# A change to a kernel

A Trainium2 kernel in Tile for eight cores. Each change is traced through the code before it is run; then its result is given, and at the end why.

## The inputs

From the reference program:

~~~python
kernel_name = 'mk_decoder_preln_d1_seqx_r8_f31f26'
~~~

The reference program's inputs, by name, type and shape, before any split over the cores:

~~~text
x: bfloat16 [16, 128, 128]
ctx_512: bfloat16 [16, 128, 64]
L0_attn_A_log: bfloat16 [128, 16]
L0_attn_D_param: bfloat16 [128]
L0_attn_Wd: bfloat16 [128, 128]
L0_attn_bd: bfloat16 [128]
L0_attn_WB: bfloat16 [128, 16]
L0_attn_bB: bfloat16 [16]
L0_attn_WC: bfloat16 [128, 16]
L0_attn_bC: bfloat16 [16]
L0_attn_Wr: bfloat16 [128, 4]
L0_attn_br: bfloat16 [4]
L0_attn_up_w: bfloat16 [4, 128, 512]
L0_attn_up_b: bfloat16 [4, 512]
L0_attn_down_w: bfloat16 [4, 512, 128]
L0_attn_down_b: bfloat16 [4, 128]
L0_attn_ln_w: bfloat16 [128]
L0_attn_ln_b: bfloat16 [128]
L0_xattn_Wq: bfloat16 [128, 128]
L0_xattn_bq: bfloat16 [128]
L0_xattn_Wk: bfloat16 [64, 128]
L0_xattn_bk: bfloat16 [128]
L0_xattn_Wv: bfloat16 [64, 128]
L0_xattn_bv: bfloat16 [128]
L0_ffn_wg: bfloat16 [128, 8]
L0_ffn_fc1_w: bfloat16 [8, 512, 128]
L0_ffn_fc1_b: bfloat16 [8, 512]
L0_ffn_fc2_w: bfloat16 [8, 512, 128]
L0_ffn_fc2_b: bfloat16 [8, 128]
L0_ffn_ln_gamma: bfloat16 [128]
L0_ffn_ln_beta: bfloat16 [128]
~~~

## The kernel

This version passes the check below.

~~~python
import contextlib
import ml_dtypes
import numpy as np
from concourse import dve_ops, mybir
from concourse.kernels.custom_comms.mesh import tile_mesh_allgather_device
import concourse.bass as bass
F32 = mybir.dt.float32
BF = mybir.dt.bfloat16
F16 = mybir.dt.float16
I32 = mybir.dt.int32
U32 = mybir.dt.uint32
A = mybir.AluOpType
AF = mybir.ActivationFunctionType
X = mybir.AxisListType.X
ET = mybir.EngineType
CORES = ("core_a", "core_b", "hbm")
NB, T, D, S = 2, 128, 128, 16
E1, E2, C = 4, 8, 4
CAP = 640.0
WARM = 7
GROUPS = [list(range(8))]
def input_shard_spec():
    return {"x": (CORES, None, None), "ctx_512": (CORES, None, None)}
def kernel(tc, ins, outs):
    nc = tc.nc
    v, act, pool, pe, sp = nc.vector, nc.scalar, nc.gpsimd, nc.tensor, nc.sync
    def P(name):
        return ins[name].ap() if hasattr(ins[name], "ap") and callable(ins[name].ap) else ins[name][:]
    eye = np.eye(128)
    tri = np.triu(np.ones((128, 128)))
    c16 = np.concatenate([eye, tri, np.ones((128, 128)), np.eye(128, 1) @ np.ones((1, 128))], 1).astype(np.float16)
    c16_d = nc.inline_tensor(c16, "c16")
    cbf_d = nc.inline_tensor(eye.astype(ml_dtypes.bfloat16), "cbf")
    before = np.zeros((8, 128, 8), np.float32)
    for r in range(8):
        before[r, :, :r] = 1.0
    before_d = nc.inline_tensor(before, "before")
    iota_d = nc.inline_tensor(np.tile(np.arange(8, dtype=np.float32), (128, 1)), "iota8")
    with (
        tc.sbuf_pool(name="w", bufs=1) as w,
        tc.sbuf_pool(name="wk", bufs=2) as wk,
        tc.psum_pool(name="big", bufs=2) as pbig,
        tc.psum_pool(name="sm", bufs=4) as psm,
        contextlib.ExitStack() as in_order,
    ):
        def ordered():
            in_order.enter_context(tc.manual_schedule(engines={ET.PE, ET.Activation, ET.DVE, ET.Pool, ET.SP}))
        ordered()
        n_big = [0]
        def big(shape, dt=F32):
            n_big[0] += 1
            return pbig.tile(shape, dt, tag="big", name=f"big{n_big[0]}")
        def small(shape, dt=F32):
            n_big[0] += 1
            return psm.tile(shape, dt, tag="sm", name=f"sm{n_big[0]}")
        def load(name, shape, ap, eng, dt=BF):
            t = w.tile(shape, dt, name=name)
            eng.dma_start(out=t[:], in_=ap)
            return t
        def padded(name, shape):
            t = w.tile(shape, BF, name=name)
            v.memset(t[:], 0.0)
            return t
        def bc(ap, n=128):
            return ap[:].unsqueeze(0).to_broadcast([n, ap.shape[0]])
        warm = w.tile([128, 512], F16, name="warm")
        v.memset(warm[:], 0.0)
        eps5 = w.tile([128, 1], F32, name="eps5")
        v.memset(eps5[:], 1e-5)
        nc.scalar.preload_act_table_set("natural_log_exp_and_others")
        x_tok = [load(f"x_tok{b}", [T, D], P("x")[b], sp) for b in range(NB)]
        k16 = load("k16", [128, 512], c16_d[:, :], act, F16)
        alog = load("alog", [D, S], P("L0_attn_A_log")[:, :], act)
        bbc, wbc = padded("bbc", [128, 1]), padded("wbc", [D, 128])
        bd = load("bd", [D, 1], P("L0_attn_bd").unsqueeze(1), pool)
        pool.dma_start(out=bbc[0:S, :], in_=P("L0_attn_bB").unsqueeze(1))
        pool.dma_start(out=bbc[S : 2 * S, :], in_=P("L0_attn_bC").unsqueeze(1))
        wd = load("wd", [D, D], P("L0_attn_Wd")[:, :], sp)
        sp.dma_start(out=wbc[:, 0:S], in_=P("L0_attn_WB")[:, :])
        sp.dma_start(out=wbc[:, S : 2 * S], in_=P("L0_attn_WC")[:, :])
        upb, f1b = padded("upb", [128, 128]), padded("f1b", [128, 128])
        bvr = padded("bvr", [128, D])
        dnb, f2b = padded("dnb", [128, E1, D]), padded("f2b", [128, E2, D])
        dcol = load("dcol", [D, 1], P("L0_attn_D_param").unsqueeze(1), sp)
        dbc = load("dbc", [128, D], bc(P("L0_attn_D_param")), sp)
        kbf = load("kbf", [128, 128], cbf_d[:, :], sp)
        sp.dma_start(out=upb[:, 0:16].rearrange("p (e c) -> p e c", c=C), in_=P("L0_attn_up_b").rearrange("e (p c) -> p e c", c=C))
        wr = load("wr", [D, E1], P("L0_attn_Wr")[:, :], sp)
        brb = load("brb", [128, E1], bc(P("L0_attn_br")), sp)
        up = load("up", [D, E1, 512], P("L0_attn_up_w").rearrange("e d f -> d e f"), sp)
        dn = load("dn", [128, E1, C, D], P("L0_attn_down_w").rearrange("e (p c) d -> p e c d", c=C), sp)
        sp.dma_start(out=dnb[0:1, :, :], in_=P("L0_attn_down_b").unsqueeze(0))
        ctx = load("ctx", [128, NB, 64], P("ctx_512").rearrange("b k d -> k b d"), sp)
        wq = load("wq", [D, D], P("L0_xattn_Wq")[:, :], sp)
        wkk = load("wkk", [64, D], P("L0_xattn_Wk")[:, :], sp)
        wv = load("wv", [64, D], P("L0_xattn_Wv")[:, :], sp)
        bqc = load("bqc", [D, 1], P("L0_xattn_bq").unsqueeze(1), sp)
        bkc = load("bkc", [D, 1], P("L0_xattn_bk").unsqueeze(1), sp)
        sp.dma_start(out=bvr[0:1, :], in_=P("L0_xattn_bv").unsqueeze(0))
        lnw = load("lnw", [128, D], bc(P("L0_attn_ln_w")), sp)
        lnb = load("lnb", [128, D], bc(P("L0_attn_ln_b")), sp)
        fc1 = load("fc1", [128, E2, C, D], P("L0_ffn_fc1_w").rearrange("e (p c) d -> p e c d", c=C), sp)
        sp.dma_start(out=f1b[:, 0:32].rearrange("p (e c) -> p e c", c=C), in_=P("L0_ffn_fc1_b").rearrange("e (p c) -> p e c", c=C))
        fc2 = load("fc2", [128, E2, C, D], P("L0_ffn_fc2_w").rearrange("e (p c) d -> p e c d", c=C), sp)
        sp.dma_start(out=f2b[0:1, :, :], in_=P("L0_ffn_fc2_b").unsqueeze(0))
        wg = load("wg", [D, E2], P("L0_ffn_wg")[:, :], sp)
        gam = load("gam", [128, D], bc(P("L0_ffn_ln_gamma")), sp)
        bet = load("bet", [128, D], bc(P("L0_ffn_ln_beta")), sp)
        iota = load("iota", [128, 8], iota_d[:, :], sp, F32)
        id16, tri16, one16, sel0 = (k16[:, 128 * i : 128 * i + 128] for i in range(4))
        def mean_var(name, src):
            st = wk.tile([128, 6], F32, name=f"st_{name}")
            mv = wk.tile([128, 2], F32, name=f"mv_{name}")
            v.bn_stats(out=st[:], in_=src)
            v.bn_aggr(out=mv[:], in_=st[:])
            return mv
        def rstd_act(name, mv):
            rs = wk.tile([128, 1], F32, name=f"rs_{name}")
            act.activation(rs[:], mv[:, 1:2], AF.Ln, bias=eps5[:])
            act.activation(rs[:], rs[:], AF.Exp, scale=-0.5)
            return rs
        def rstd_pool(name, mv):
            ve = wk.tile([128, 1], F32, name=f"ve_{name}")
            rs = wk.tile([128, 1], F32, name=f"rs_{name}")
            v.tensor_scalar(out=ve[:], in0=mv[:, 1:2], scalar1=1e-5, scalar2=None, op0=A.add)
            pool.tensor_tensor(out=rs[:], in0=ve[:], in1=nhalf[:, 0:1], op=A.pow)
            return rs
        HS = 8
        def halves(name):
            return [[w.tile([128, HS, T], F16, name=f"{name}{b}{i}") for i in range(2)] for b in range(NB)]
        def per_batch(name, dt=F16):
            return [w.tile([128, 1, 128], dt, name=f"{name}{b}") for b in range(NB)]
        h, hc, aa, bt, csb, bsb = (halves(n) for n in ("h", "hc", "aa", "bt", "csb", "bsb"))
        xnT, dl, BT = per_batch("xnT"), per_batch("dl"), per_batch("BT")
        xn32, xnD, x0b, xnT32 = (per_batch(n, F32) for n in ("xn32", "xnD", "x0b", "xnTf"))
        lg = [w.tile([T, 8], F32, name=f"lg{b}") for b in range(NB)]
        sb16 = w.tile([128, NB, 128], F16, name="sb16")
        vaug = w.tile([128, NB, 132], F16, name="vaug")
        nhalf = w.tile([128, 1], F32, name="nhalf")
        econst = w.tile([128, 8], F32, name="econst")
        for b in range(NB):
            v.memset(lg[b][:], -1e30)
            for i in range(2):
                v.memset(aa[b][i][:, :, 0:1], 0.0)
        v.memset(sb16[:], 0.0)
        v.memset(vaug[:, :, 128:129], 1.0)
        v.memset(nhalf[:], -0.5)
        v.memset(econst[:], float(np.e))
        wp = big([128, 2, 512])
        for i in range(WARM):
            pe.matmul(wp[:, 0, :], warm[:, 0:128], warm[:], start=i == 0, stop=i == WARM - 1)
        expA = w.tile([D, S], F16, name="expA")
        dgA = [w.tile([128, HS, 128], F16, name=f"dgA{i}") for i in range(2)]
        eye32 = w.tile([128, 128], F32, name="eye32")
        pool.tensor_copy(eye32[:], id16)
        mvs, rss = [None] * NB, [None] * NB
        xn = [wk.tile([128, D], F16, name="xn") for b in range(NB)]
        def normed(out, b):
            v.tensor_scalar(out=out, in0=x_tok[b][:], scalar1=mvs[b][:, 0:1], scalar2=rss[b][:], op0=A.subtract, op1=A.mult)
        xT_p = [small([128, T], F16) for b in range(NB)]
        mvs[0] = mean_var("ln0", x_tok[0][:])
        rss[0] = rstd_act("ln0", mvs[0])
        act.activation(expA[:], alog[:], AF.Exp)
        for i in range(2):
            pool.tensor_tensor(out=dgA[i][:], in0=id16.unsqueeze(1).to_broadcast([128, HS, 128]),
                               in1=expA[:, HS * i : HS * i + HS].unsqueeze(2).to_broadcast([128, HS, 128]), op=A.mult)
        st1 = wk.tile([128, 6], F32, name="st_ln0")
        mvs[1] = wk.tile([128, 2], F32, name="mv_ln0")
        v.bn_stats(out=st1[:], in_=x_tok[1][:])
        normed(xn[0][:], 0)
        v.bn_aggr(out=mvs[1][:], in_=st1[:])
        rss[1] = rstd_act("ln0", mvs[1])
        pe.transpose(xT_p[0][:], xn[0][:], id16)
        normed(xn32[0][:, 0, :], 0)
        v.tensor_copy(xnT[0][:, 0, :], xT_p[0][:])
        normed(xn[1][:], 1)
        pe.transpose(xT_p[1][:], xn[1][:], id16)
        bd32 = w.tile([D, 1], F32, name="bd32")
        v.tensor_copy(bd32[:], bd[:])
        bbc32 = w.tile([128, 1], F32, name="bbc32")
        v.tensor_copy(bbc32[:], bbc[:])
        za = [wk.tile([128, T], F32, name="za") for b in range(NB)]
        zr = [wk.tile([128, T], F32, name="zr") for b in range(NB)]
        z = [None] * NB
        def project(b):
            z[b] = small([128, 2, T])
            pe.matmul(z[b][:, 0, :], wd[:], xnT[b][:, 0, :], start=True, stop=True)
            pe.matmul(z[b][:, 1, :], wbc[:], xnT[b][:, 0, :], start=True, stop=True)
        def softplus(b):
            act.activation(za[b][:], z[b][:, 0, :], AF.Abs, bias=bd32[:])
            act.activation(za[b][:], za[b][:], AF.Exp, scale=-1.0)
            act.activation(za[b][:], za[b][:], AF.Ln, bias=1.0)
        def positive(b):
            v.tensor_scalar(out=BT[b][:, 0, :], in0=z[b][:, 1, :], scalar1=bbc32[:], scalar2=None, op0=A.add)
            v.tensor_scalar(out=zr[b][:], in0=z[b][:, 0, :], scalar1=bd32[:], scalar2=0.0, op0=A.add, op1=A.max)
        def add_delta(b):
            v.tensor_tensor(out=dl[b][:, 0, :], in0=za[b][:], in1=zr[b][:], op=A.add)
        def spread(b, r0):
            p = big([128, HS, T])
            for j in range(HS):
                pe.matmul(p[:, j, :], id16[:, r0 + j : r0 + j + 1].to_broadcast([128, 128]), BT[b][:, 0, :], start=True, stop=True)
            return p
        def flat(t):
            return t[:].rearrange("p s t -> p (s t)")
        def over(t):
            return t[:].to_broadcast([128, HS, T])
        def front_a(b, i):
            p = big([128, HS, T])
            for j in range(HS):
                pe.matmul(p[:, j, :], dgA[i][:, j, :], dl[b][:, 0, :], start=True, stop=True)
            act.activation(aa[b][i][:, :, 1:T], p[:, :, 1:T], AF.Exp, scale=-1.0)
        def front_b(b, i):
            act.copy(bsb[b][i][:], spread(b, HS * i)[:])
        def front_u(b, i, eng, src=None):
            eng.tensor_tensor(out=bt[b][i][:], in0=(src or bsb[b][i])[:], in1=over(dl[b]), op=A.mult)
        def front_clip(b, i):
            v.tensor_scalar(out=bt[b][i][:], in0=bt[b][i][:], scalar1=2.0, scalar2=-2.0, op0=A.min, op1=A.max)
        def front_x(b, i, eng):
            eng.tensor_tensor(out=bt[b][i][:], in0=bt[b][i][:], in1=over(xnT[b]), op=A.mult)
        def front_c(b, i):
            act.copy(csb[b][i][:], spread(b, S + HS * i)[:])
        def scan_half(b, i):
            v.tensor_tensor_scan(out=flat(h[b][i]), data0=flat(aa[b][i]), data1=flat(bt[b][i]), initial=0.0, op0=A.mult, op1=A.add)
        def gram(b, i, g):
            for j in range(HS):
                pe.matmul(g[:], h[b][i][:, j, :], h[b][i][:, j, :], start=i == 0 and j == 0, stop=i == 1 and j == HS - 1)
        def read_out(b, i, eng):
            eng.tensor_tensor(out=hc[b][i][:], in0=h[b][i][:], in1=csb[b][i][:], op=A.mult)
        def clip_flags(b, g):
            junk = wk.tile([128, 128], F32, name="gjunk")
            dg = wk.tile([128, 1], F32, name="gdiag")
            v.custom_op(dve_ops.TENSOR_TENSOR_REDUCE_MULT_MAX, out=junk[:], in0=g[:], in1=id16, s0=0.0, s1=1.0, accum_out=dg[:])
            fl = wk.tile([128, 1], F16, name="gflag")
            v.tensor_scalar(out=fl[:], in0=dg[:], scalar1=9900.0, scalar2=None, op0=A.is_ge)
            cp = small([128, 1])
            pe.matmul(cp[:], one16, fl[:], start=True, stop=True)
            return cp
        def clip_count(cp):
            ci = wk.tile([1, 1], I32, name="gcnt")
            v.tensor_copy(ci[:], cp[0:1, :])
            return v.value_load(ci[0:1, 0:1])
        ssT = [w.tile([128, T], F16, name=f"ssT{b}") for b in range(NB)]
        ssT32 = [w.tile([128, T], F32, name=f"ssTf{b}") for b in range(NB)]
        ss = [w.tile([T, D], F32, name=f"ss{b}") for b in range(NB)]
        def sum_T(b, i, yT):
            for j in range(HS):
                pe.matmul(yT[:], id16, hc[b][i][:, j, :], start=i == 0 and j == 0, stop=i == 1 and j == HS - 1)
        def state_tok(b):
            y = small([T, 128])
            for s in range(S):
                pe.matmul(y[:], hc[b][s // HS][:, s % HS, :], id16, start=s == 0, stop=s == S - 1)
            v.tensor_tensor(out=ss[b][:], in0=xnD[b][:, 0, :], in1=y[:], op=A.add)
        def state_T(b, out, yT):
            v.scalar_tensor_tensor(out=out[b][:], in0=xnT32[b][:, 0, :], scalar=dcol32[:], in1=yT[:], op0=A.mult, op1=A.add)
        redo_y = w.tile([128, 2, T], F32, name="redo_y")
        def clip_redo(b):
            with tc.tile_critical(name=f"redo{b}"):
                for i in range(2):
                    hh, ai, bi = h[b][i], aa[b][i], bt[b][i]
                    v.tensor_scalar(out=hh[:, :, 0:1], in0=bi[:, :, 0:1], scalar1=100.0, scalar2=-100.0, op0=A.min, op1=A.max)
                    v.drain()
                    with v.Fori(1, T) as t:
                        now, before_t = bass.ds(t, 1), bass.ds(t - 1, 1)
                        v.tensor_tensor(out=hh[:, :, now], in0=ai[:, :, now], in1=hh[:, :, before_t], op=A.mult)
                        v.drain()
                        v.tensor_tensor(out=hh[:, :, now], in0=hh[:, :, now], in1=bi[:, :, now], op=A.add)
                        v.drain()
                        v.tensor_scalar(out=hh[:, :, now], in0=hh[:, :, now], scalar1=100.0, scalar2=-100.0, op0=A.min, op1=A.max)
                        v.drain()
                    read_out(b, i, v)
                v.drain()
                for i in range(2):
                    v.reduce_sum(out=redo_y[:, i, :], in_=hc[b][i][:].rearrange("p s t -> p t s"), axis=X)
                v.drain()
                v.tensor_tensor(out=redo_y[:, 0, :], in0=redo_y[:, 0, :], in1=redo_y[:, 1, :], op=A.add)
                v.drain()
                v.scalar_tensor_tensor(out=ssT32[b][:], in0=xnT32[b][:, 0, :], scalar=dcol32[:], in1=redo_y[:, 0, :], op0=A.mult, op1=A.add)
                v.drain()
                v.tensor_copy(ssT[b][:], ssT32[b][:])
        upbT = w.tile([128, 128], BF, name="upbT")
        f1bT = w.tile([128, 128], BF, name="f1bT")
        f1T = w.tile([128, E2, C, 128], BF, name="f1T")
        m16 = w.tile([128, NB, 128], F16, name="m16")
        ctxT = w.tile([64, NB, 128], BF, name="ctxT")
        wqT = w.tile([128, 128], BF, name="wqT")
        kT = w.tile([128, NB, 128], F16, name="kT")
        bk32 = w.tile([D, 1], F32, name="bk32")
        def prep_att1():
            tp = small([128, 4, 128], BF)
            for b in range(NB):
                pe.transpose(tp[:64, b, :], ctx[:, b, :], kbf[:])
            pe.transpose(tp[:, 2, :], wq[:], kbf[:])
            act.copy(ctxT[:], tp[:64, 0:NB, :])
            act.copy(wqT[:], tp[:, 2, :])
        def prep_att2():
            kp = small([128, NB, 128])
            pe.matmul(kp[:].rearrange("p b k -> p (b k)"), wkk[:], ctxT[:].rearrange("p b k -> p (b k)"), start=True, stop=True)
            act.activation(kT[:], kp[:], AF.Identity, bias=bk32[:])
            vp = small([128, NB, 128])
            for b in range(NB):
                pe.matmul(vp[:, b, :], ctxT[:, b, :], wv[:], start=True, stop=False)
                pe.matmul(vp[:, b, :], sel0, bvr[:], start=False, stop=True)
            act.copy(vaug[:, :, 0:128], vp[:])
        def prep_att3():
            mp = small([128, NB, 128])
            pe.matmul(mp[:].rearrange("p b k -> p (b k)"), wqT[:], kT[:].rearrange("p b k -> p (b k)"), start=True, stop=True)
            act.copy(m16[:], mp[:])
            sp_ = small([1, NB, 128])
            pe.matmul(sp_[:].rearrange("p b k -> p (b k)"), bqc[:], kT[:].rearrange("p b k -> p (b k)"), start=True, stop=True)
            act.copy(sb16[0:1, :, :], sp_[:])
        def prep_up():
            tp = small([128, 128], BF)
            pe.transpose(tp[:], upb[:], kbf[:])
            act.copy(upbT[:], tp[:])
        def prep_f1b():
            tp = small([128, 128], BF)
            pe.transpose(tp[:], f1b[:], kbf[:])
            act.copy(f1bT[:], tp[:])
        def prep_f1(q):
            p = small([128, 8, 128], BF)
            for j in range(8):
                e, c = divmod(8 * q + j, C)
                pe.transpose(p[:, j, :], fc1[:, e, c, :], kbf[:])
            act.copy(f1T[:, 2 * q : 2 * q + 2, :, :].rearrange("p e c h -> p (e c) h"), p[:])
        def hidden(wT, bT, xT, e0, name):
            p = big([128, 2, C, T])
            for i in range(2):
                e = e0 + i
                pe.matmul(p[:, i, :, :], bT[:], kbf[:, e * C : e * C + C].unsqueeze(2).to_broadcast([128, C, T]), start=True, stop=False)
                for c in range(C):
                    pe.matmul(p[:, i, c, :], wT(e, c), xT[:], start=False, stop=c == C - 1)
            hid = wk.tile([128, 2, C, T], F16, name=name)
            act.activation(hid[:], p[:], AF.Silu)
            return hid
        st = [dict() for _ in range(NB)]
        def moe_route_a(b):
            q = st[b]
            lp = small([T, E1])
            pe.matmul(lp[:], ssT32[b][:], wr32[:], start=True, stop=True)
            v.tensor_tensor(out=lg[b][:, 0:E1], in0=lp[:], in1=brb[:], op=A.add)
            m8 = wk.tile([T, 8], F32, name="m8")
            ix = wk.tile([T, 8], U32, name="ix")
            v.max(out=m8[:], in_=lg[b][:])
            v.max_index(ix[:], m8[:], lg[b][:])
            nd = wk.tile([T, E1], F32, name="nd")
            v.tensor_scalar(out=nd[:], in0=lg[b][:, 0:E1], scalar1=m8[:, 0:1], scalar2=None, op0=A.subtract)
            q["pr"] = wk.tile([T, E1], F32, name="pr")
            pool.tensor_tensor(out=q["pr"][:], in0=econst[:, 0:E1], in1=nd[:], op=A.pow)
            q["ixf"] = wk.tile([T, 1], F32, name="ixf")
            v.tensor_copy(q["ixf"][:], ix[:, 0:1])
        def moe_route_b(b):
            q = st[b]
            sm = wk.tile([T, 1], F32, name="smx")
            v.reduce_sum(out=sm[:], in_=q["pr"][:], axis=X)
            v.reciprocal(sm[:], sm[:])
            q["g"] = wk.tile([T, E1], F32, name="g1")
            v.tensor_scalar(out=q["g"][:], in0=iota[:, 0:E1], scalar1=q["ixf"][:], scalar2=sm[:], op0=A.is_equal, op1=A.mult)
        def moe_up(b, k):
            st[b][f"hid{k}"] = hidden(lambda e, c: up[:, e, c::C], upbT, ssT[b], 2 * k, "hid")
        def moe_down(b, k):
            q = st[b]
            if k == 0:
                q["yo"] = small([T, E1, D])
                pe.matmul(q["yo"][:], sel0, dnb[:], start=True, stop=False)
                q["acc"] = ss[b]
            for e in (2 * k, 2 * k + 1):
                for c in range(C):
                    pe.matmul(q["yo"][:, e, :], q[f"hid{k}"][:, e % 2, c, :], dn[:, e, c, :], start=False, stop=e == E1 - 1 and c == C - 1)
        def moe_add(b, e):
            q = st[b]
            nacc = wk.tile([T, D], F32, name=f"acc{e % 2}")
            v.scalar_tensor_tensor(out=nacc[:], in0=q["yo"][:, e, :], scalar=q["g"][:, e : e + 1], in1=q["acc"][:], op0=A.mult, op1=A.add)
            q["acc"] = nacc
        def ln_a(b, name, src):
            q = st[b]
            q["mv"] = mean_var(name, src)
            q["rs"] = rstd_pool(name, q["mv"])
        def scaled(b, wgt):
            q = st[b]
            q["t"] = wk.tile([T, D], F32, name="lt")
            v.scalar_tensor_tensor(out=q["t"][:], in0=q["acc"][:], scalar=q["mv"][:, 0:1], in1=wgt[:], op0=A.subtract, op1=A.mult)
        def ln1_a(b):
            ln_a(b, "ln1", st[b]["acc"][:])
            scaled(b, lnw)
        def ln1_b(b):
            q = st[b]
            q["x1"] = wk.tile([T, D], F32, name="x1")
            v.scalar_tensor_tensor(out=q["x1"][:], in0=q["t"][:], scalar=q["rs"][:], in1=x0b[b][:, 0, :], op0=A.mult, op1=A.add)
            ln_a(b, "ln2", q["x1"][:])
        def normalize(b, name, src):
            q = st[b]
            q["n"] = wk.tile([T, D], F16, name=f"n_{name}")
            v.tensor_scalar(out=q["n"][:], in0=src[:], scalar1=q["mv"][:, 0:1], scalar2=q["rs"][:], op0=A.subtract, op1=A.mult)
            q["nTp"] = small([128, T], F16)
            pe.transpose(q["nTp"][:], q["n"][:], id16)
        def flip(b, name):
            q = st[b]
            q["nT"] = wk.tile([128, T], F16, name=f"nT_{name}")
            v.tensor_copy(q["nT"][:], q["nTp"][:])
        def scores(b):
            q = st[b]
            s = q["s"] = small([T, 128])
            sT = q["sT"] = small([128, T])
            pe.matmul(s[:], sel0, sb16[:, b, :], start=True, stop=False)
            pe.matmul(s[:], q["nT"][:], m16[:, b, :], start=False, stop=True)
            pe.matmul(sT[:], sb16[:, b, :], sel0, start=True, stop=False)
            pe.matmul(sT[:], m16[:, b, :], q["nT"][:], start=False, stop=False)
        def probs(b):
            q = st[b]
            mx = wk.tile([T, 1], F32, name="mx")
            v.reduce_max(out=mx[:], in_=q["s"][:], axis=X)
            dm = wk.tile([T, T], F16, name="dm")
            v.tensor_scalar(out=dm[:], in0=id16, scalar1=mx[:], scalar2=-1.0, op0=A.mult, op1=A.mult)
            pe.matmul(q["sT"][:], one16, dm[:], start=False, stop=True)
            pT = wk.tile([128, T], F16, name="pT")
            act.activation(pT[:], q["sT"][:], AF.Exp)
            q["o"] = small([T, 132])
            pe.matmul(q["o"][:, 0:129], pT[:], vaug[:, b, 0:129], start=True, stop=True)
        def attended(b):
            q = st[b]
            rc = wk.tile([T, 1], F32, name="rc")
            v.reciprocal(rc[:], q["o"][:, 128:129])
            q["x2"] = wk.tile([T, D], F32, name="x2")
            v.scalar_tensor_tensor(out=q["x2"][:], in0=q["o"][:, 0:128], scalar=rc[:], in1=q["x1"][:], op0=A.mult, op1=A.add)
            ln_a(b, "ln3", q["x2"][:])
            q["x2b"] = wk.tile([T, D], F32, name="x2b")
            pool.tensor_tensor(out=q["x2b"][:], in0=q["x2"][:], in1=bet[:], op=A.add)
        mk = w.tile([T, NB, 16], F16, name="mk")
        gt = w.tile([T, NB, 16], F32, name="gt")
        def route2_a(b):
            q = st[b]
            lp = small([T, E2])
            pe.matmul(lp[:], q["nT"][:], wg[:], start=True, stop=True)
            l8 = wk.tile([T, 8], F32, name="l8")
            v.tensor_copy(l8[:], lp[:])
            m8 = wk.tile([T, 8], F32, name="m82")
            ix = wk.tile([T, 8], U32, name="ix2")
            v.max(out=m8[:], in_=l8[:])
            v.max_index(ix[:], m8[:], l8[:])
            d = wk.tile([T, 1], F32, name="d2")
            v.tensor_tensor(out=d[:], in0=m8[:, 1:2], in1=m8[:, 0:1], op=A.subtract)
            q["r"] = wk.tile([T, 1], F32, name="r2")
            pool.tensor_tensor(out=q["r"][:], in0=econst[:, 0:1], in1=d[:], op=A.pow)
            ixf = wk.tile([T, 2], F32, name="ixf2")
            v.tensor_copy(ixf[:], ix[:, 0:2])
            for k in range(2):
                v.tensor_scalar(out=mk[:, b, 8 * k : 8 * k + 8], in0=iota[:], scalar1=ixf[:, k : k + 1], scalar2=None, op0=A.is_equal)
        def route2_b(b):
            q = st[b]
            g = wk.tile([T, 2], F32, name="gg2")
            v.tensor_scalar(out=g[:, 0:1], in0=q["r"][:], scalar1=1.0, scalar2=None, op0=A.add)
            v.reciprocal(g[:, 0:1], g[:, 0:1])
            v.tensor_tensor(out=g[:, 1:2], in0=g[:, 0:1], in1=q["r"][:], op=A.mult)
            for k in range(2):
                v.tensor_scalar(out=gt[:, b, 8 * k : 8 * k + 8], in0=mk[:, b, 8 * k : 8 * k + 8], scalar1=g[:, k : k + 1], scalar2=None, op0=A.mult)
        def ffn_bias(b, sizes):
            q = st[b]
            q["slot"] = [(i, k) for i, n in enumerate(sizes) for k in range(n)]
            q["yo"] = [small([T, n, D]) for n in sizes]
            for i, n in enumerate(sizes):
                e = q["slot"].index((i, 0))
                pe.matmul(q["yo"][i][:], sel0, f2b[:, e : e + n, :], start=True, stop=False)
        def ffn_up(b, k):
            st[b][f"hid{k}"] = hidden(lambda e, c: f1T[:, e, c, :], f1bT, st[b]["nT"], 2 * k, "hid2")
        def ffn_down(b, k):
            q = st[b]
            for e in (2 * k, 2 * k + 1):
                i, m = q["slot"][e]
                for c in range(C):
                    pe.matmul(q["yo"][i][:, m, :], q[f"hid{k}"][:, e % 2, c, :], fc2[:, e, c, :], start=False, stop=(i, m + 1) not in q["slot"] and c == C - 1)
        cnt_all = w.tile([128, 8, 16], F32, name="cnt_all")
        gfin = w.tile([T, NB, 8], F32, name="gfin")
        cum = w.tile([128, 2, 16], F32, name="cum")
        def count():
            ct = small([128, 3, 16])
            pe.matmul(ct[:, 2, :], one16, mk[:, 0, :], start=True, stop=False)
            pe.matmul(ct[:, 2, :], one16, mk[:, 1, :], start=False, stop=True)
            mine = w.tile([128, 16], F32, name="cnt_mine")
            v.tensor_copy(mine[:], ct[:, 2, :])
            tile_mesh_allgather_device(tc, cnt_all[:], mine[:], "R p f -> S p R f", replica_groups=GROUPS)
            pe.matmul(ct[:, 0, :], tri16, mk[:, 0, :], start=True, stop=True)
            pe.matmul(ct[:, 1, :], one16, mk[:, 0, :], start=True, stop=False)
            pe.matmul(ct[:, 1, :], tri16, mk[:, 1, :], start=False, stop=True)
            return ct
        def capacity(ct):
            v.tensor_copy(cum[:], ct[:, 0:2, :])
            pm = w.tile([128, 8, 16], F32, name="pm")
            v.tensor_tensor(out=pm[:], in0=cnt_all[:], in1=bef[:].unsqueeze(2).to_broadcast([128, 8, 16]), op=A.mult)
            base = w.tile([128, 16], F32, name="base")
            v.reduce_sum(out=base[:], in_=pm[:].rearrange("p r j -> p j r"), axis=X)
            tot = w.tile([128, 8], F32, name="tot")
            v.reduce_sum(out=tot[:], in_=cnt_all[:, :, 0:8].rearrange("p r j -> p j r"), axis=X)
            v.tensor_tensor(out=base[:, 8:16], in0=base[:, 8:16], in1=tot[:], op=A.add)
            v.tensor_tensor(out=cum[:], in0=cum[:], in1=base[:].unsqueeze(1).to_broadcast([128, 2, 16]), op=A.add)
            v.scalar_tensor_tensor(out=cum[:], in0=cum[:], scalar=CAP + 0.5, in1=gt[:], op0=A.is_le, op1=A.mult)
            v.tensor_tensor(out=gfin[:], in0=cum[:, :, 0:8], in1=cum[:, :, 8:16], op=A.add)
        def ffn_add(b, e):
            q = st[b]
            if e == 0:
                q["part"] = [q["n"], None]
            i, m = q["slot"][e]
            nacc = wk.tile([T, D], F32, name=f"facc{e % 4}")
            y, g, old = q["yo"][i][:, m, :], gfin[:, b, e : e + 1], q["part"][e % 2]
            if old is None:
                v.tensor_scalar(out=nacc[:], in0=y, scalar1=g, scalar2=None, op0=A.mult)
            else:
                v.scalar_tensor_tensor(out=nacc[:], in0=y, scalar=g, in1=old[:], op0=A.mult, op1=A.add)
            q["part"][e % 2] = nacc
        def ln4_a(b):
            q = st[b]
            q["acc"] = wk.tile([T, D], F32, name="facc")
            v.tensor_tensor(out=q["acc"][:], in0=q["part"][0][:], in1=q["part"][1][:], op=A.add)
            ln_a(b, "ln4", q["acc"][:])
            scaled(b, gam)
        def send(b):
            q = st[b]
            o = w.tile([T, D], BF, name=f"o{b}")
            v.scalar_tensor_tensor(out=o[:], in0=q["t"][:], scalar=q["rs"][:], in1=q["x2b"][:], op0=A.mult, op1=A.add)
            ev = w.tile([T, 8, D], BF, name=f"ev{b}")
            tile_mesh_allgather_device(tc, ev[:], o[:], "R p f -> S p R f", replica_groups=GROUPS)
            sp.dma_start(out=outs[0].rearrange("(r b) t d -> b t r d", b=NB)[b], in_=ev[:])
        project(0)
        softplus(0)
        positive(0)
        v.tensor_copy(xnT[1][:, 0, :], xT_p[1][:])
        project(1)
        b00 = spread(0, 0)
        positive(1)
        softplus(1)
        front_b(0, 1)
        normed(xn32[1][:, 0, :], 1)
        add_delta(0)
        front_u(0, 0, v, b00)
        add_delta(1)
        front_a(0, 0)
        front_a(0, 1)
        dcol32 = w.tile([D, 1], F32, name="dcol32")
        pool.tensor_copy(dcol32[:], dcol[:])
        for b in range(NB):
            pool.tensor_tensor(out=xnD[b][:, 0, :], in0=xn32[b][:, 0, :], in1=dbc[:], op=A.mult)
        wr32 = w.tile([128, E1], F32, name="wr32")
        pool.tensor_copy(wr32[:], wr[:])
        front_clip(0, 0)
        front_x(0, 0, v)
        front_u(0, 1, v)
        front_clip(0, 1)
        front_x(0, 1, pool)
        scan_half(0, 0)
        front_b(1, 0)
        front_b(1, 1)
        front_u(1, 1, pool)
        x32_p = small([128, NB, T])
        for b in range(NB):
            pe.transpose(x32_p[:, b, :], xn32[b][:, 0, :], eye32[:])
        front_c(0, 0)
        for b in range(NB):
            act.copy(xnT32[b][:, 0, :], x32_p[:, b, :])
        front_u(1, 0, v)
        front_clip(1, 0)
        front_x(1, 0, pool)
        read_out(0, 0, v)
        scan_half(0, 1)
        front_c(0, 1)
        g = small([T, T])
        gram(0, 0, g)
        front_a(1, 0)
        yT = small([128, T])
        sum_T(0, 0, yT)
        front_a(1, 1)
        prep_up()
        front_c(1, 0)
        read_out(0, 1, v)
        front_clip(1, 1)
        front_x(1, 1, pool)
        pool.tensor_copy(bk32[:], bkc[:])
        for b in range(NB):
            pool.tensor_tensor(out=x0b[b][:, 0, :], in0=x_tok[b][:], in1=lnb[:], op=A.add)
        gram(0, 1, g)
        sum_T(0, 1, yT)
        cp = clip_flags(0, g)
        state_T(0, ssT, yT)
        flag = clip_count(cp)
        state_T(0, ssT32, yT)
        front_c(1, 1)
        prep_att1()
        in_order.close()
        with tc.If(flag > 0):
            clip_redo(0)
        ordered()
        scan_half(1, 0)
        moe_up(0, 0)
        moe_up(0, 1)
        moe_route_a(0)
        prep_att2()
        read_out(1, 0, pool)
        scan_half(1, 1)
        state_tok(0)
        g = small([T, T])
        gram(1, 0, g)
        prep_att3()
        moe_down(0, 0)
        moe_down(0, 1)
        prep_f1b()
        prep_f1(0)
        yT = small([128, T])
        sum_T(1, 0, yT)
        prep_f1(1)
        read_out(1, 1, v)
        moe_route_b(0)
        gram(1, 1, g)
        sum_T(1, 1, yT)
        cp = clip_flags(1, g)
        moe_add(0, 0)
        state_T(1, ssT, yT)
        flag = clip_count(cp)
        moe_add(0, 1)
        state_T(1, ssT32, yT)
        pid = pool.partition_id()
        bef = w.tile([128, 8], F32, name="bef")
        pool.dma_start(out=bef[:], in_=before_d[bass.ds(pid, 1), :, :].rearrange("o p r -> (o p) r"))
        in_order.close()
        with tc.If(flag > 0):
            clip_redo(1)
        ordered()
        moe_add(0, 2)
        moe_up(1, 0)
        moe_add(0, 3)
        moe_up(1, 1)
        prep_f1(2)
        prep_f1(3)
        ln1_a(0)
        moe_route_a(1)
        state_tok(1)
        moe_down(1, 0)
        ln1_b(0)
        moe_route_b(1)
        moe_down(1, 1)
        normalize(0, "ln2", st[0]["x1"])
        flip(0, "ln2")
        scores(0)
        moe_add(1, 0)
        moe_add(1, 1)
        probs(0)
        moe_add(1, 2)
        moe_add(1, 3)
        attended(0)
        ln1_a(1)
        normalize(0, "ln3", st[0]["x2"])
        ln1_b(1)
        flip(0, "ln3")
        route2_a(0)
        ffn_bias(0, (4, 4))
        ffn_up(0, 0)
        normalize(1, "ln2", st[1]["x1"])
        flip(1, "ln2")
        ffn_up(0, 1)
        scores(1)
        route2_b(0)
        ffn_down(0, 0)
        probs(1)
        ffn_up(0, 2)
        ffn_down(0, 1)
        attended(1)
        ffn_up(0, 3)
        ffn_down(0, 2)
        normalize(1, "ln3", st[1]["x2"])
        flip(1, "ln3")
        route2_a(1)
        ct = count()
        ffn_down(0, 3)
        ffn_up(1, 0)
        route2_b(1)
        ffn_up(1, 1)
        capacity(ct)
        ffn_bias(1, (4, 2, 2))
        ffn_down(1, 0)
        ffn_up(1, 2)
        for e in range(E2):
            ffn_add(0, e)
        ffn_down(1, 1)
        ffn_up(1, 3)
        ln4_a(0)
        for e in range(4):
            ffn_add(1, e)
        send(0)
        ffn_down(1, 2)
        ffn_add(1, 4)
        ffn_add(1, 5)
        ffn_down(1, 3)
        ffn_add(1, 6)
        ffn_add(1, 7)
        ln4_a(1)
        send(1)
~~~

## The check

Each version is built for the chip and then run in the instruction-level simulator with its race detector on. The run must end, and the outputs must be finite and agree with the reference within bounds. A version can fail by a data race, a semaphore race, a deadlock, NaN or inf, wrong values, a read of memory that it has not written, or a refusal by the build. The simulator fills memory that was never written with NaN and refuses most reads of bytes that still belong to an earlier tile. Tile gives a tile its slot at its first write; tiles of one tag take their slots in the order in which the code first writes them, while other ready work may be reordered; a deadlock over slots is found when the kernel is built.

## Change 1, to the kernel above

~~~diff
--- before.py
+++ after.py
@@ -1,4 +1,3 @@
-import contextlib
 import ml_dtypes
 import numpy as np
 from concourse import dve_ops, mybir
@@ -41,11 +40,8 @@
         tc.sbuf_pool(name="wk", bufs=2) as wk,
         tc.psum_pool(name="big", bufs=2) as pbig,
         tc.psum_pool(name="sm", bufs=4) as psm,
-        contextlib.ExitStack() as in_order,
+        tc.manual_schedule(engines={ET.PE, ET.Activation, ET.DVE, ET.Pool, ET.SP}),
     ):
-        def ordered():
-            in_order.enter_context(tc.manual_schedule(engines={ET.PE, ET.Activation, ET.DVE, ET.Pool, ET.SP}))
-        ordered()
         n_big = [0]
         def big(shape, dt=F32):
             n_big[0] += 1
@@ -120,12 +116,13 @@
             act.activation(rs[:], rs[:], AF.Exp, scale=-0.5)
             return rs
         def rstd_pool(name, mv):
+            rs = wk.tile([128, 1], F32, name=f"rs_{name}")
             ve = wk.tile([128, 1], F32, name=f"ve_{name}")
-            rs = wk.tile([128, 1], F32, name=f"rs_{name}")
             v.tensor_scalar(out=ve[:], in0=mv[:, 1:2], scalar1=1e-5, scalar2=None, op0=A.add)
-            pool.tensor_tensor(out=rs[:], in0=ve[:], in1=nhalf[:, 0:1], op=A.pow)
+            pool.tensor_tensor(out=rs[:], in0=ve[:], in1=nhalf[:], op=A.pow)
             return rs
         HS = 8
+        st = [dict() for _ in range(NB)]
         def halves(name):
             return [[w.tile([128, HS, T], F16, name=f"{name}{b}{i}") for i in range(2)] for b in range(NB)]
         def per_batch(name, dt=F16):
@@ -137,6 +134,7 @@
         sb16 = w.tile([128, NB, 128], F16, name="sb16")
         vaug = w.tile([128, NB, 132], F16, name="vaug")
         nhalf = w.tile([128, 1], F32, name="nhalf")
+        v.memset(nhalf[:], -0.5)
         econst = w.tile([128, 8], F32, name="econst")
         for b in range(NB):
             v.memset(lg[b][:], -1e30)
@@ -144,7 +142,6 @@
                 v.memset(aa[b][i][:, :, 0:1], 0.0)
         v.memset(sb16[:], 0.0)
         v.memset(vaug[:, :, 128:129], 1.0)
-        v.memset(nhalf[:], -0.5)
         v.memset(econst[:], float(np.e))
         wp = big([128, 2, 512])
         for i in range(WARM):
@@ -174,7 +171,6 @@
         normed(xn32[0][:, 0, :], 0)
         v.tensor_copy(xnT[0][:, 0, :], xT_p[0][:])
         normed(xn[1][:], 1)
-        pe.transpose(xT_p[1][:], xn[1][:], id16)
         bd32 = w.tile([D, 1], F32, name="bd32")
         v.tensor_copy(bd32[:], bd[:])
         bbc32 = w.tile([128, 1], F32, name="bbc32")
@@ -190,6 +186,9 @@
             act.activation(za[b][:], z[b][:, 0, :], AF.Abs, bias=bd32[:])
             act.activation(za[b][:], za[b][:], AF.Exp, scale=-1.0)
             act.activation(za[b][:], za[b][:], AF.Ln, bias=1.0)
+        def positive_act(b):
+            act.activation(BT[b][:, 0, :], z[b][:, 1, :], AF.Identity, bias=bbc32[:])
+            act.activation(zr[b][:], z[b][:, 0, :], AF.Relu, bias=bd32[:])
         def positive(b):
             v.tensor_scalar(out=BT[b][:, 0, :], in0=z[b][:, 1, :], scalar1=bbc32[:], scalar2=None, op0=A.add)
             v.tensor_scalar(out=zr[b][:], in0=z[b][:, 0, :], scalar1=bd32[:], scalar2=0.0, op0=A.add, op1=A.max)
@@ -245,16 +244,19 @@
         def sum_T(b, i, yT):
             for j in range(HS):
                 pe.matmul(yT[:], id16, hc[b][i][:, j, :], start=i == 0 and j == 0, stop=i == 1 and j == HS - 1)
-        def state_tok(b):
-            y = small([T, 128])
+        def sum_tok(b):
+            y = st[b]["y"] = small([T, 128])
             for s in range(S):
                 pe.matmul(y[:], hc[b][s // HS][:, s % HS, :], id16, start=s == 0, stop=s == S - 1)
-            v.tensor_tensor(out=ss[b][:], in0=xnD[b][:, 0, :], in1=y[:], op=A.add)
+        def state_tok(b):
+            v.tensor_tensor(out=ss[b][:], in0=xnD[b][:, 0, :], in1=st[b]["y"][:], op=A.add)
         def state_T(b, out, yT):
             v.scalar_tensor_tensor(out=out[b][:], in0=xnT32[b][:, 0, :], scalar=dcol32[:], in1=yT[:], op0=A.mult, op1=A.add)
         redo_y = w.tile([128, 2, T], F32, name="redo_y")
         def clip_redo(b):
-            with tc.tile_critical(name=f"redo{b}"):
+            redone = tc.alloc_semaphore(f"redone{b}")
+            used = [redo_y, dcol32, ssT[b], ssT32[b], xnT32[b]] + [q[b][i] for q in (h, hc, aa, bt, csb) for i in range(2)]
+            with tc.tile_critical(name=f"redo{b}", done={(redone, 1): used}):
                 for i in range(2):
                     hh, ai, bi = h[b][i], aa[b][i], bt[b][i]
                     v.tensor_scalar(out=hh[:, :, 0:1], in0=bi[:, :, 0:1], scalar1=100.0, scalar2=-100.0, op0=A.min, op1=A.max)
@@ -276,7 +278,7 @@
                 v.drain()
                 v.scalar_tensor_tensor(out=ssT32[b][:], in0=xnT32[b][:, 0, :], scalar=dcol32[:], in1=redo_y[:, 0, :], op0=A.mult, op1=A.add)
                 v.drain()
-                v.tensor_copy(ssT[b][:], ssT32[b][:])
+                v.tensor_copy(ssT[b][:], ssT32[b][:]).then_inc(redone, 1)
         upbT = w.tile([128, 128], BF, name="upbT")
         f1bT = w.tile([128, 128], BF, name="f1bT")
         f1T = w.tile([128, E2, C, 128], BF, name="f1T")
@@ -332,12 +334,12 @@
             hid = wk.tile([128, 2, C, T], F16, name=name)
             act.activation(hid[:], p[:], AF.Silu)
             return hid
-        st = [dict() for _ in range(NB)]
+        def moe_logits(b):
+            lp = st[b]["lp"] = small([T, E1])
+            pe.matmul(lp[:], ssT32[b][:], wr32[:], start=True, stop=True)
         def moe_route_a(b):
             q = st[b]
-            lp = small([T, E1])
-            pe.matmul(lp[:], ssT32[b][:], wr32[:], start=True, stop=True)
-            v.tensor_tensor(out=lg[b][:, 0:E1], in0=lp[:], in1=brb[:], op=A.add)
+            v.tensor_tensor(out=lg[b][:, 0:E1], in0=q["lp"][:], in1=brb[:], op=A.add)
             m8 = wk.tile([T, 8], F32, name="m8")
             ix = wk.tile([T, 8], U32, name="ix")
             v.max(out=m8[:], in_=lg[b][:])
@@ -371,22 +373,22 @@
             nacc = wk.tile([T, D], F32, name=f"acc{e % 2}")
             v.scalar_tensor_tensor(out=nacc[:], in0=q["yo"][:, e, :], scalar=q["g"][:, e : e + 1], in1=q["acc"][:], op0=A.mult, op1=A.add)
             q["acc"] = nacc
-        def ln_a(b, name, src):
+        def ln_a(b, name, src, rstd):
             q = st[b]
             q["mv"] = mean_var(name, src)
-            q["rs"] = rstd_pool(name, q["mv"])
+            q["rs"] = rstd(name, q["mv"])
         def scaled(b, wgt):
             q = st[b]
             q["t"] = wk.tile([T, D], F32, name="lt")
             v.scalar_tensor_tensor(out=q["t"][:], in0=q["acc"][:], scalar=q["mv"][:, 0:1], in1=wgt[:], op0=A.subtract, op1=A.mult)
-        def ln1_a(b):
-            ln_a(b, "ln1", st[b]["acc"][:])
+        def ln1_a(b, rstd=rstd_pool):
+            ln_a(b, "ln1", st[b]["acc"][:], rstd)
             scaled(b, lnw)
-        def ln1_b(b):
+        def ln1_b(b, rstd=rstd_pool):
             q = st[b]
             q["x1"] = wk.tile([T, D], F32, name="x1")
             v.scalar_tensor_tensor(out=q["x1"][:], in0=q["t"][:], scalar=q["rs"][:], in1=x0b[b][:, 0, :], op0=A.mult, op1=A.add)
-            ln_a(b, "ln2", q["x1"][:])
+            ln_a(b, "ln2", q["x1"][:], rstd)
         def normalize(b, name, src):
             q = st[b]
             q["n"] = wk.tile([T, D], F16, name=f"n_{name}")
@@ -422,7 +424,7 @@
             v.reciprocal(rc[:], q["o"][:, 128:129])
             q["x2"] = wk.tile([T, D], F32, name="x2")
             v.scalar_tensor_tensor(out=q["x2"][:], in0=q["o"][:, 0:128], scalar=rc[:], in1=q["x1"][:], op0=A.mult, op1=A.add)
-            ln_a(b, "ln3", q["x2"][:])
+            ln_a(b, "ln3", q["x2"][:], rstd_pool)
             q["x2b"] = wk.tile([T, D], F32, name="x2b")
             pool.tensor_tensor(out=q["x2b"][:], in0=q["x2"][:], in1=bet[:], op=A.add)
         mk = w.tile([T, NB, 16], F16, name="mk")
@@ -510,7 +512,7 @@
             q = st[b]
             q["acc"] = wk.tile([T, D], F32, name="facc")
             v.tensor_tensor(out=q["acc"][:], in0=q["part"][0][:], in1=q["part"][1][:], op=A.add)
-            ln_a(b, "ln4", q["acc"][:])
+            ln_a(b, "ln4", q["acc"][:], rstd_pool)
             scaled(b, gam)
         def send(b):
             q = st[b]
@@ -520,47 +522,48 @@
             tile_mesh_allgather_device(tc, ev[:], o[:], "R p f -> S p R f", replica_groups=GROUPS)
             sp.dma_start(out=outs[0].rearrange("(r b) t d -> b t r d", b=NB)[b], in_=ev[:])
         project(0)
+        pe.transpose(xT_p[1][:], xn[1][:], id16)
         softplus(0)
         positive(0)
         v.tensor_copy(xnT[1][:, 0, :], xT_p[1][:])
+        b00 = spread(0, 0)
         project(1)
-        b00 = spread(0, 0)
-        positive(1)
-        softplus(1)
-        front_b(0, 1)
-        normed(xn32[1][:, 0, :], 1)
+        positive_act(1)
         add_delta(0)
         front_u(0, 0, v, b00)
-        add_delta(1)
+        front_b(0, 1)
         front_a(0, 0)
+        front_clip(0, 0)
+        softplus(1)
         front_a(0, 1)
         dcol32 = w.tile([D, 1], F32, name="dcol32")
         pool.tensor_copy(dcol32[:], dcol[:])
-        for b in range(NB):
-            pool.tensor_tensor(out=xnD[b][:, 0, :], in0=xn32[b][:, 0, :], in1=dbc[:], op=A.mult)
-        wr32 = w.tile([128, E1], F32, name="wr32")
-        pool.tensor_copy(wr32[:], wr[:])
-        front_clip(0, 0)
         front_x(0, 0, v)
         front_u(0, 1, v)
         front_clip(0, 1)
         front_x(0, 1, pool)
         scan_half(0, 0)
+        add_delta(1)
+        front_b(1, 1)
         front_b(1, 0)
-        front_b(1, 1)
+        normed(xn32[1][:, 0, :], 1)
+        for b in range(NB):
+            pool.tensor_tensor(out=xnD[b][:, 0, :], in0=xn32[b][:, 0, :], in1=dbc[:], op=A.mult)
         front_u(1, 1, pool)
+        wr32 = w.tile([128, E1], F32, name="wr32")
+        front_c(0, 0)
+        front_u(1, 0, v)
+        front_clip(1, 0)
+        front_x(1, 0, pool)
+        pool.tensor_copy(wr32[:], wr[:])
+        pool.tensor_copy(bk32[:], bkc[:])
+        read_out(0, 0, v)
+        scan_half(0, 1)
+        front_c(0, 1)
         x32_p = small([128, NB, T])
         for b in range(NB):
             pe.transpose(x32_p[:, b, :], xn32[b][:, 0, :], eye32[:])
-        front_c(0, 0)
-        for b in range(NB):
             act.copy(xnT32[b][:, 0, :], x32_p[:, b, :])
-        front_u(1, 0, v)
-        front_clip(1, 0)
-        front_x(1, 0, pool)
-        read_out(0, 0, v)
-        scan_half(0, 1)
-        front_c(0, 1)
         g = small([T, T])
         gram(0, 0, g)
         front_a(1, 0)
@@ -572,7 +575,6 @@
         read_out(0, 1, v)
         front_clip(1, 1)
         front_x(1, 1, pool)
-        pool.tensor_copy(bk32[:], bkc[:])
         for b in range(NB):
             pool.tensor_tensor(out=x0b[b][:, 0, :], in0=x_tok[b][:], in1=lnb[:], op=A.add)
         gram(0, 1, g)
@@ -581,20 +583,18 @@
         state_T(0, ssT, yT)
         flag = clip_count(cp)
         state_T(0, ssT32, yT)
+        prep_att1()
         front_c(1, 1)
-        prep_att1()
-        in_order.close()
         with tc.If(flag > 0):
             clip_redo(0)
-        ordered()
         scan_half(1, 0)
+        read_out(1, 0, pool)
+        scan_half(1, 1)
         moe_up(0, 0)
         moe_up(0, 1)
-        moe_route_a(0)
+        moe_logits(0)
+        sum_tok(0)
         prep_att2()
-        read_out(1, 0, pool)
-        scan_half(1, 1)
-        state_tok(0)
         g = small([T, T])
         gram(1, 0, g)
         prep_att3()
@@ -604,90 +604,90 @@
         prep_f1(0)
         yT = small([128, T])
         sum_T(1, 0, yT)
+        read_out(1, 1, v)
+        moe_route_a(0)
         prep_f1(1)
-        read_out(1, 1, v)
-        moe_route_b(0)
         gram(1, 1, g)
         sum_T(1, 1, yT)
         cp = clip_flags(1, g)
-        moe_add(0, 0)
+        state_tok(0)
         state_T(1, ssT, yT)
         flag = clip_count(cp)
-        moe_add(0, 1)
         state_T(1, ssT32, yT)
+        moe_route_b(0)
+        moe_add(0, 0)
         pid = pool.partition_id()
         bef = w.tile([128, 8], F32, name="bef")
         pool.dma_start(out=bef[:], in_=before_d[bass.ds(pid, 1), :, :].rearrange("o p r -> (o p) r"))
-        in_order.close()
         with tc.If(flag > 0):
             clip_redo(1)
-        ordered()
+        moe_add(0, 1)
+        moe_up(1, 0)
+        moe_up(1, 1)
+        moe_logits(1)
+        sum_tok(1)
         moe_add(0, 2)
-        moe_up(1, 0)
         moe_add(0, 3)
-        moe_up(1, 1)
-        prep_f1(2)
-        prep_f1(3)
         ln1_a(0)
         moe_route_a(1)
+        ln1_b(0)
+        moe_down(1, 0)
         state_tok(1)
-        moe_down(1, 0)
-        ln1_b(0)
         moe_route_b(1)
         moe_down(1, 1)
+        prep_f1(2)
         normalize(0, "ln2", st[0]["x1"])
+        moe_add(1, 0)
         flip(0, "ln2")
         scores(0)
-        moe_add(1, 0)
         moe_add(1, 1)
+        moe_add(1, 2)
         probs(0)
-        moe_add(1, 2)
+        prep_f1(3)
         moe_add(1, 3)
+        ln1_a(1, rstd_act)
         attended(0)
-        ln1_a(1)
+        ln1_b(1, rstd_act)
         normalize(0, "ln3", st[0]["x2"])
-        ln1_b(1)
+        normalize(1, "ln2", st[1]["x1"])
+        flip(1, "ln2")
+        scores(1)
         flip(0, "ln3")
+        probs(1)
         route2_a(0)
+        attended(1)
         ffn_bias(0, (4, 4))
         ffn_up(0, 0)
-        normalize(1, "ln2", st[1]["x1"])
-        flip(1, "ln2")
+        route2_b(0)
         ffn_up(0, 1)
-        scores(1)
-        route2_b(0)
-        ffn_down(0, 0)
-        probs(1)
-        ffn_up(0, 2)
-        ffn_down(0, 1)
-        attended(1)
-        ffn_up(0, 3)
-        ffn_down(0, 2)
         normalize(1, "ln3", st[1]["x2"])
         flip(1, "ln3")
         route2_a(1)
         ct = count()
+        ffn_down(0, 0)
+        ffn_up(0, 2)
+        ffn_down(0, 1)
+        ffn_up(0, 3)
+        route2_b(1)
+        ffn_down(0, 2)
+        ffn_up(1, 0)
         ffn_down(0, 3)
-        ffn_up(1, 0)
-        route2_b(1)
         ffn_up(1, 1)
         capacity(ct)
-        ffn_bias(1, (4, 2, 2))
+        for e in range(E2):
+            ffn_add(0, e)
+        ffn_bias(1, (4, 4))
         ffn_down(1, 0)
         ffn_up(1, 2)
-        for e in range(E2):
-            ffn_add(0, e)
+        ln4_a(0)
         ffn_down(1, 1)
         ffn_up(1, 3)
-        ln4_a(0)
         for e in range(4):
             ffn_add(1, e)
         send(0)
         ffn_down(1, 2)
-        ffn_add(1, 4)
-        ffn_add(1, 5)
         ffn_down(1, 3)
-        ffn_add(1, 6)
-        ffn_add(1, 7)
+        for e in range(4, 8):
+            ffn_add(1, e)
         ln4_a(1)
         send(1)
~~~

### Trace

1. Hunks in order.
 - `contextlib` goes; one `tc.manual_schedule(engines={PE, Activation, DVE, Pool, SP})` now covers the whole body, both `tc.If` blocks included.
 - `rstd_pool`: tile order swapped, `nhalf[:]` for `nhalf[:, 0:1]`; the `nhalf` memset and `st` move earlier.
 - The second `xT_p` transpose moves behind `project(0)`.
 - `positive_act` is new: two ACT activations from PSUM `z[1]` into `BT[1]`, `zr[1]`.
 - `state_tok` is split into `sum_tok` (PE, PSUM tag `sm`) and `state_tok` (DVE).
 - `clip_redo` gets semaphore `redone`, a `done=` map and `.then_inc(redone, 1)`.
 - `moe_logits` (tag `sm`) is split from `moe_route_a`.
 - `ln_a` takes an `rstd` function.
 - The main sequence is reordered; `ffn_bias(1, (4, 2, 2))` becomes `(4, 4)`.

2. `nhalf` is [128, 1], so `nhalf[:]` names the same bytes as before, and its memset still precedes every `rstd_pool` call. `st` now exists before `sum_tok` uses it. Both small edits close.

3. `positive_act`: Identity with bias `bbc32` equals the add, and Relu(z + bd32) equals add then max with 0. Both read PSUM from ScalarE, which the Trainium skill's PSUM page allows, and write SBUF. `bbc32` and `bd32` are written on DVE before `project(0)` in the code. The operands are legal and the values agree.

4. PSUM space: `big` has 2 buffers of [128, 8, 128] fp32, 4 KiB each, so 4 banks. `sm` has 4 buffers of one 2 KiB bank each, so 4 banks. All 8 banks are taken, and `sm` can hold exactly four live tiles. Two of the splits lengthen the life of an `sm` tile, so the slots must be walked.

5. Opening `sm` walk, in order of first PE write: xT0, z0, xT1, z1.
 - xT0 is released by the copy into `xnT[0]`, xT1 by the copy into `xnT[1]`, which comes before `project(1)` needs it.
 - z0 is released by Abs in `softplus(0)` and by `positive(0)`; z1 by `positive_act(1)` and Abs in `softplus(1)`.
 - Then x32_p, g, yT and prep_up's tp take the four slots. x32_p is freed by its ACT copies and tp by its copy, so cp and `prep_att1`'s tp find slots.
 
 At most four are live, and the copies that free x32_p and tp wait on no later PE instruction.

6. First trips of `big`: wp is warm-up and has no reader. b00 is held until `front_u(0, 0, v, b00)`, which needs `add_delta(0)`, and that needs `softplus(0)` and `positive(0)`. Those read z0, written in `project(0)`, ahead of b00. The next `big` users, `front_b(0, 1)` and `front_a(0, 0)`, can wait for that without a cycle.

7. After the first `If`, does the split `sum_tok(0)` leave enough `sm` slots? By now g, yT and cp of batch 0 are released: `clip_flags`, both `state_T` calls and `clip_count` precede the `If`. PE first writes then run as follows.
 - `moe_logits(0)`: lp. Live: lp.
 - `sum_tok(0)`: y. Live: lp, y.
 - `prep_att2`: kp, vp. Live: 4, and both are freed by ACT (`kT` activation, `vaug` copy).
 - `gram(1, 0, g)`: g. Live: lp, y, g.
 - `prep_att3`: mp, then sp_, each freed by an ACT copy. These can pass one at a time.
 - `moe_down(0, 0)`: yo, `small([T, E1, D])`, 4*128*4 = 2048 bytes. Live: lp, y, g, yo.

8. `prep_f1b` needs a slot with four live. lp is released by the first op of `moe_route_a(0)`. On DVE that follows `scan_half(1, 0)`, `scan_half(1, 1)` and `read_out(1, 1, v)`. The scans need `aa`, `bt` of batch 1, and the read-out needs `csb[1][1]` from `front_c(1, 1)`; all lie earlier. So DVE reaches the read of lp without any PE instruction past `prep_f1b`. PE stalls, then proceeds: a delay, not a cycle. Live then: y, g, yo, plus tp, freed by `act.copy(f1bT[:], tp[:])`.

9. `prep_f1(0)` takes that slot and frees it by its ACT copy. Then `sum_T(1, 0, yT)` writes the new yT in it. It needs `hc[1][0]` from `read_out(1, 0, pool)`, which comes after `scan_half(1, 0)` and before these lines. Live: y, g, yo, yT, so all four.

10. Next on PE is `prep_f1(1)`, whose `p = small([128, 8, 128], BF)` is a fifth `sm` tile, 8*128*2 = 2048 bytes, one bank. Which of the four can be released before it?
 - y: its only reader is `v.tensor_tensor(out=ss[b][:], in0=xnD[b][:, 0, :], in1=st[b]["y"][:], op=A.add)` in `state_tok(0)`, which now stands after `cp = clip_flags(1, g)`.
 - g: read by the `custom_op` in `clip_flags(1, g)`; its accumulation ends only in `gram(1, 1, g)`, which stands after `prep_f1(1)` on PE.
 - yT: read by `state_T(1, ...)`; its sum ends in `sum_T(1, 1, yT)`, also after `prep_f1(1)` on PE.
 - yo: read last by `moe_add(0, 3)`, after the second `If`.

11. The cycle is then: PE's transpose into p waits for a slot. The earliest candidate is y, freed by `state_tok(0)` on DVE. DVE holds that behind `clip_flags(1, g)`, whose `custom_op` waits for `gram(1, 1, g)`. That gram sits on PE behind the transpose into p. `manual_schedule` names both ET.PE and ET.DVE, so their code order is kept.

12. Does the same point close before the change? There `state_tok(0)` wrote and read y before `gram(1, 0, g)`, and DVE reached the read after `scan_half(1, 1)` alone. At `prep_f1(1)` the live tiles were g, yo and yT, so p was the fourth. The split and the later read of y add the fifth. Could freedom to reorder save it? `state_tok(0)` is ready early (xnD and y exist), and hoisting it over `clip_flags` would free y, but DVE is listed as manually ordered.

13. Remaining places, briefly.
 - The `hid2` pair: each `ffn_up` follows the `ffn_down` that frees its buffer; for example `ffn_up(1, 1)` follows `ffn_down(0, 3)`. This closes.
 - `scores(1)` with nTp of batch 0 live: nTp0, s, sT; `probs(1)` adds o after `flip(0, "ln3")`. At most four, with release in order.
 - `ffn_bias(1, (4, 4))`: yo of batch 1 takes two slots while batch 0's two are freed by `ffn_add(0, e)`, which follows `capacity(ct)`, the last reader of ct. No cycle appears.
 - `redone` inside an `If`: how the builder settles a `done` semaphore in an untaken branch is not printed, and the Trainium skill does not say.

14. Weighing: step 11 is a cycle over `sm` slots that holds on every schedule keeping PE and DVE in code order, and such a cycle is met when the kernel is built. The `done` map and the `If` under manual order are only open possibilities. The forecast is a deadlock at `prep_f1(1)`, with y, g, yo and yT holding all four banks.

Verdict before the run: it deadlocks (chance of passing: 8 in 100).

### Result

The version deadlocked.

~~~text
concourse.bass_interp.DeadlockException: Deadlock detected!
Tile sm37_706 (needed by I-707, InstMatmult from kernel.py::325) is waiting for a slot of tag 'sm' of pool 'sm' (bufs=4); all of that tag's slots are held by sm27_613, sm30_639, sm33_654, sm36_685.
If the tiles on a line above must be live at the same time, raise bufs= for their tag or give some of them another tag.
Core 0, ins I-708, InstMatmult from kernel.py::325 deadlocked waiting for instruction I-707, InstMatmult from kernel.py::325 to start in instruction I-708
Core 0, ins I-709, InstMatmult from kernel.py::325 deadlocked waiting for instruction I-708, InstMatmult from kernel.py::325 to start in instruction I-709
Core 0, ins I-711, InstMatmult from kernel.py::325 deadlocked waiting for instruction I-710, InstMatmult from kernels/tile_own_d
~~~

## Trying a fix

Step 11 found it. `sm37` is `prep_f1(1)`'s `p`; holders `sm27`, `sm30`, `sm33`, `sm36` are `y`, `g`, `yo`, `yT`. The repair must put `y`'s reader ahead of `clip_flags(1, g)` on DVE; only `state_tok(0)` moves, to just behind `moe_route_a(0)`.

~~~diff
--- before.py
+++ after.py
@@ -607,9 +607,9 @@
         read_out(1, 1, v)
         moe_route_a(0)
+        state_tok(0)
         prep_f1(1)
         gram(1, 1, g)
         sum_T(1, 1, yT)
         cp = clip_flags(1, g)
-        state_tok(0)
         state_T(1, ssT, yT)
         flag = clip_count(cp)
~~~

`state_tok(0)` then needs only `xnD[0]` and the finished `y`, so DVE frees `y` without PE passing `prep_f1(1)`. Live there: `g`, `yo`, `yT`, `p`, four of four. The batch 1 walk also stays within four: `prep_f1(2)` can take the slot that `moe_add(0, 3)` frees, and `ffn_bias(1, (4, 4))` the one `capacity` frees. The open risk is what the deadlock hid: the `done` map inside `tc.If` under manual order. Chance of passing: 77 in 100.

The patched version passed the check.

The pass confirms that `sm` can be served in code order on PE and DVE once `state_tok(0)` stands before `prep_f1(1)`; the patched version was not run on a chip. The patch removes the cycle itself, because the reader of `y` no longer stands behind `clip_flags(1, g)` on DVE. The text before the run says that the repair must put that reader there, which is too strict: with `prep_f1(1)` behind `gram(1, 1, g)` on PE, `clip_flags(1, g)` could free `g` for `p`. That version was not run. It gives up only the late place of `state_tok(0)` behind `clip_flags(1, g)`; the `sum_tok` split stays. `state_tok(1)` needs no such move, since no PE work that it waits for stands behind a slot that it frees.

## Why change 1 failed

The deciding rule is that a tile's first write waits for a slot, and that `tc.manual_schedule` lets neither PE nor DVE step round a wait. That the rule decides here is read from `bufs=4`, the code order and the message. Before the change `state_tok(0)` wrote and read `y` ahead of `gram(1, 0, g)`, so that slot was free again well before `prep_f1(1)`.

On a chip. The build stops while the instructions are being ordered, so no program exists and nothing reaches a chip.

The trace in hindsight. Steps 7 to 11 decided it, and their live set holds.

Step 12 is false in "DVE reached the read after `scan_half(1, 1)` alone": in the earlier kernel `scan_half(1, 0)` and the DVE operations of `moe_route_a(0)` also stood ahead of it. Its conclusion of three live tiles holds.

Step 13 named no second fault, only a doubt: `redone` and its `done=` map inside an `If`. It rested on unprinted builder behaviour. The patched version keeps those lines and passes the check, so the build and that run accept them; whether the run entered either `If` is not printed. The remaining slot walks in step 13 are consistent with that pass.

To carry over. When a change moves the last reader of a tile later under a manual order, in PSUM or in SBUF, list the live tiles of that tag at each later first write. If all slots are taken, check whether every holder's last reader waits on work queued behind that write; one holder that can be freed without that work is enough to go on, as `lp` was at `prep_f1b`.
